# Flamingo two-layer kernel: routing-weight hand-off through DRAM, credits on the down-projection handshake, and vector-engine ordering waits

A Trainium2 kernel in raw Bass, reviewed for correctness before it was run.

## The reference

~~~python
import numpy as np
import jax
import jax.numpy as jnp
def _softmax(x, axis=-1):
    return jax.nn.softmax(x, axis=axis)
def _gelu(x):
    return jax.nn.gelu(x, approximate=True)
def _silu(x):
    return jax.nn.silu(x)
def _sigmoid(x):
    return jax.nn.sigmoid(x)
def _layernorm(x, axis=-1, eps=1e-05):
    m = jnp.mean(x, axis=axis, keepdims=True)
    v = jnp.var(x, axis=axis, keepdims=True)
    return (x - m) / jnp.sqrt(v + eps)
def _scatter_add(tgt, idx, src, axis=0):
    return tgt.at[idx].add(src)
def _segment_sum(src, seg, n):
    return jax.ops.segment_sum(src, seg, n)
kernel_name = 'mk_flamingo_gated_d2_seqx_r8_6593bd'
def setup_inputs(seed: int=0):
    np.random.seed(seed)
    _w = jnp.asarray
    def _rec_inputs():
        import jax
        import jax.numpy as jnp
        _rk = jax.random.key(seed)
        x = -0.000125 + 0.9999 * jax.random.normal(jax.random.fold_in(_rk, 1), (8, 128, 256), jnp.float32)
        _lenS = 128 - jax.random.randint(jax.random.fold_in(_rk, 7), (8,), 0, max(1, 128 // 4) + 1, jnp.int32)
        _lenS2 = 128 - jax.random.randint(jax.random.fold_in(_rk, 8), (8,), 0, max(1, 128 // 4) + 1, jnp.int32)
        _ctx_2048P = jax.random.normal(jax.random.fold_in(_rk, 11), (8, 16, 256), jnp.float32)
        _ctx_2048c = jax.random.dirichlet(jax.random.fold_in(_rk, 511), 0.3 * jnp.ones((16,), jnp.float32), (8, 128))
        _ctx_2048t = jnp.einsum('bsk,bkd->bsd', _ctx_2048c, _ctx_2048P)
        _ctx_2048t = _ctx_2048t * jax.lax.rsqrt(jnp.mean(jnp.square(_ctx_2048t)) + 1e-12) * 0.953939
        ctx_2048 = -0.000514642 + 1.00011 * (_ctx_2048t + 0.3 * jax.random.normal(jax.random.fold_in(_rk, 611), (8, 128, 256), jnp.float32))
        _validS = jnp.arange(128)[None, :] < _lenS[:, None]
        _validS2 = jnp.arange(128)[None, :] < _lenS2[:, None]
        _causal = jnp.tril(jnp.ones((128, 128), dtype=bool))
        mask_BxS2_bk0 = jnp.logical_not(jnp.broadcast_to(_validS2[:, :], (8, 128)))
        _g = jax.random.normal(jax.random.fold_in(_rk, 9001), (2, 2), jnp.float32)
        _g = jnp.sign(_g) * jnp.maximum(jnp.abs(_g), 1.0) + (_g == 0) * 1.0
        g_xattn = _g[0]
        g_ffn = _g[1]
        return (x, ctx_2048, mask_BxS2_bk0, g_xattn, g_ffn)
    x, ctx_2048, mask_BxS2_bk0, g_xattn, g_ffn = _rec_inputs()
    def _L0_xattn_setup():
        import jax, jax.numpy as jnp
        import numpy as np
        key = jax.random.key(seed)
        k1, k2, k3 = jax.random.split(key, 3)
        B, S, D, M = (8, 256, 256, 128)
        hidden_states = jax.random.normal(k1, (B, S, D), dtype=jnp.float32)
        memory_tokens = jax.random.normal(k2, (B, M, D), dtype=jnp.float32)
        memory_mask = jax.random.randint(k3, (B, M), 0, 2).astype(jnp.bool_)
        return {'hidden_states': hidden_states, 'memory_tokens': memory_tokens, 'memory_mask': memory_mask}
    _L0_xattn_all = _L0_xattn_setup()
    _L0_xattn_in = {k: v for k, v in _L0_xattn_all.items() if k in ()}
    del _L0_xattn_all
    def _L0_ffn_setup():
        import jax, jax.numpy as jnp
        import numpy as np
        B, S, D, F, E, K = (2, 256, 256, 1024, 8, 2)
        key = jax.random.key(seed)
        k0, k1, k2, k3 = jax.random.split(key, 4)
        scale = lambda k, shape, fan_in: jax.random.normal(k, shape, jnp.float32) * fan_in ** (-0.5)
        return {'inputs': jax.random.normal(k0, (B, S, D), jnp.float32), 'gate_w': scale(k1, (D, E), D), 'gate_b': jnp.zeros((E,), jnp.float32), 'w1': scale(k2, (E, D, F), D), 'b1': jnp.zeros((E, F), jnp.float32), 'w2': scale(k3, (E, F, D), F), 'b2': jnp.zeros((E, D), jnp.float32)}
    _L0_ffn_all = _L0_ffn_setup()
    _L0_ffn_in = {k: v for k, v in _L0_ffn_all.items() if k in ('gate_w', 'gate_b', 'w1', 'b1', 'w2', 'b2')}
    del _L0_ffn_all
    def _L1_xattn_setup():
        import jax, jax.numpy as jnp
        import numpy as np
        from math import sqrt
        key = jax.random.key(seed)
        kq, kk, kv = jax.random.split(key, 3)
        B, D, N = (8, 128, 256)
        Q = jax.random.normal(kq, (B, D, N), dtype=jnp.float32)
        K = jax.random.normal(kk, (B, D, N), dtype=jnp.float32)
        V = jax.random.normal(kv, (B, D, N), dtype=jnp.float32)
        return {'Q': Q, 'K': K, 'V': V}
    _L1_xattn_all = _L1_xattn_setup()
    _L1_xattn_in = {k: v for k, v in _L1_xattn_all.items() if k in ()}
    del _L1_xattn_all
    def _L1_ffn_setup():
        import jax, jax.numpy as jnp
        import numpy as np
        B, S, H = (2, 64, 256)
        E, I, K = (64, 176, 6)
        NS = 2
        SH_I = I * NS
        key = jax.random.key(seed)
        ks = jax.random.split(key, 6)
        s = 0.02
        return {'hidden_states': jax.random.normal(ks[0], (B, S, H), jnp.float32), 'gate_w': jax.random.normal(ks[1], (E, H), jnp.float32) * s, 'experts_w1': jax.random.normal(ks[2], (E, I, H), jnp.float32) * s, 'experts_w2': jax.random.normal(ks[3], (E, H, I), jnp.float32) * s, 'shared_gate_up': jax.random.normal(ks[4], (2 * SH_I, H), jnp.float32) * s, 'shared_down': jax.random.normal(ks[5], (H, SH_I), jnp.float32) * s}
    _L1_ffn_all = _L1_ffn_setup()
    _L1_ffn_in = {k: v for k, v in _L1_ffn_all.items() if k in ('gate_w', 'experts_w1', 'experts_w2', 'shared_gate_up', 'shared_down')}
    del _L1_ffn_all
    return {'x': x, 'ctx_2048': ctx_2048, 'mask_BxS2_bk0': mask_BxS2_bk0, 'g_xattn': g_xattn, 'g_ffn': g_ffn, 'L0_ffn_gate_w': _L0_ffn_in['gate_w'], 'L0_ffn_gate_b': _L0_ffn_in['gate_b'], 'L0_ffn_w1': _L0_ffn_in['w1'], 'L0_ffn_b1': _L0_ffn_in['b1'], 'L0_ffn_w2': _L0_ffn_in['w2'], 'L0_ffn_b2': _L0_ffn_in['b2'], 'L1_ffn_gate_w': _L1_ffn_in['gate_w'], 'L1_ffn_experts_w1': _L1_ffn_in['experts_w1'], 'L1_ffn_experts_w2': _L1_ffn_in['experts_w2'], 'L1_ffn_shared_gate_up': _L1_ffn_in['shared_gate_up'], 'L1_ffn_shared_down': _L1_ffn_in['shared_down']}
def reference(x, ctx_2048, mask_BxS2_bk0, g_xattn, g_ffn, L0_ffn_gate_w, L0_ffn_gate_b, L0_ffn_w1, L0_ffn_b1, L0_ffn_w2, L0_ffn_b2, L1_ffn_gate_w, L1_ffn_experts_w1, L1_ffn_experts_w2, L1_ffn_shared_gate_up, L1_ffn_shared_down):
    import jax
    import jax.numpy as jnp
    def _L0_xattn_ref(hidden_states, memory_tokens, memory_mask):
        import jax, jax.numpy as jnp
        import numpy as np
        B, S, D = hidden_states.shape
        scale = 1.0 / jnp.sqrt(jnp.asarray(D, hidden_states.dtype))
        scores = jnp.einsum('bsd,bmd->bsm', hidden_states, memory_tokens) * scale
        neg_inf = jnp.asarray(-1e+30, scores.dtype)
        scores = jnp.where(memory_mask[:, None, :], scores, neg_inf)
        attn = jax.nn.softmax(scores, axis=-1)
        readout = jnp.einsum('bsm,bmd->bsd', attn, memory_tokens)
        valid_b = jnp.any(memory_mask, axis=-1)
        out = jnp.where(valid_b[:, None, None], readout, jnp.zeros_like(readout))
        return out
    def _L0_ffn_ref(inputs, gate_w, gate_b, w1, b1, w2, b2):
        import jax, jax.numpy as jnp
        import numpy as np
        B, S, D, F, E, K = (2, 256, 256, 1024, 8, 2)
        x = inputs.reshape(-1, inputs.shape[-1])
        n = x.shape[0]
        gate_probs = jax.nn.softmax(x @ gate_w + gate_b, axis=-1)
        weights, selected = jax.lax.top_k(gate_probs, K)
        weights = weights / jnp.sum(weights, axis=-1, keepdims=True)
        comb = jnp.zeros((n, E), x.dtype).at[jnp.arange(n)[:, None], selected].set(weights)
        h = jax.nn.gelu(jnp.einsum('nd,edf->enf', x, w1) + b1[:, None, :])
        expert_out = jnp.einsum('enf,efd->end', h, w2) + b2[:, None, :]
        out = jnp.einsum('ne,end->nd', comb, expert_out)
        return out.reshape(inputs.shape[:-1] + (out.shape[-1],))
    def _L1_xattn_ref(Q, K, V):
        import jax, jax.numpy as jnp
        import numpy as np
        from math import sqrt
        dk = Q.shape[1]
        x = jnp.einsum('bdn,bdm->bnm', Q, K) / sqrt(dk)
        score = jax.nn.sigmoid(x)
        out = jnp.einsum('bvn,bnm->bvm', V, score)
        return out
    def _L1_ffn_ref(hidden_states, gate_w, experts_w1, experts_w2, shared_gate_up, shared_down):
        import jax, jax.numpy as jnp
        import numpy as np
        B, S, H = (2, 64, 256)
        E, I, K = (64, 176, 6)
        NS = 2
        SH_I = I * NS
        orig_shape = hidden_states.shape
        x = hidden_states.reshape(-1, orig_shape[-1])
        router_logits = x @ gate_w.T
        probs = jax.nn.softmax(router_logits, axis=-1)
        topk_w, topk_idx = jax.lax.top_k(probs, K)
        topk_w = topk_w / jnp.sum(topk_w, axis=-1, keepdims=True)
        combine = jnp.sum(jax.nn.one_hot(topk_idx, E, dtype=x.dtype) * topk_w[..., None], axis=1)
        h = jax.nn.silu(jnp.einsum('th,eih->tei', x, experts_w1))
        y = jnp.einsum('tei,ehi->teh', h, experts_w2)
        routed_out = jnp.einsum('teh,te->th', y, combine)
        gu = x @ shared_gate_up.T
        g, u = jnp.split(gu, 2, axis=-1)
        shared_out = jax.nn.silu(g) * u @ shared_down.T
        return (routed_out + shared_out).reshape(orig_shape)
    x = x + jnp.tanh(g_xattn[0]) * _L0_xattn_ref(_layernorm(x, axis=-1), ctx_2048, mask_BxS2_bk0)
    x = x + jnp.tanh(g_ffn[0]) * _L0_ffn_ref(_layernorm(x, axis=-1), L0_ffn_gate_w, L0_ffn_gate_b, L0_ffn_w1, L0_ffn_b1, L0_ffn_w2, L0_ffn_b2)
    x = x + jnp.tanh(g_xattn[1]) * _L1_xattn_ref(_layernorm(x, axis=-1), ctx_2048, ctx_2048)
    x = x + jnp.tanh(g_ffn[1]) * _L1_ffn_ref(_layernorm(x, axis=-1), L1_ffn_gate_w, L1_ffn_experts_w1, L1_ffn_experts_w2, L1_ffn_shared_gate_up, L1_ffn_shared_down)
    return x
_drawn_inputs = setup_inputs
def setup_inputs(seed=0):
    import zlib
    import numpy as np
    out = dict(_drawn_inputs(seed))
    spreads = {'g_ffn': (-1.0, 0.6),
     'L0_ffn_gate_b': (0.0, 0.71),
     'L0_ffn_b1': (0.0, 0.8),
     'L0_ffn_b2': (0.0, 0.684)}
    factors = {'L1_ffn_gate_w': 8.0,
     'L1_ffn_experts_w1': 8.0,
     'L1_ffn_experts_w2': 8.0,
     'L1_ffn_shared_gate_up': 8.0,
     'L1_ffn_shared_down': 8.0}
    for name, (base, spread) in spreads.items():
        noise = np.random.default_rng([zlib.crc32(name.encode()), seed]).standard_normal(out[name].shape)
        drawn = base * np.exp(spread * noise) if base else spread * noise
        out[name] = jnp.asarray(drawn.astype(out[name].dtype))
    for name, factor in factors.items():
        out[name] = (out[name] * factor).astype(out[name].dtype)
    return out
~~~

## The kernel before

This version failed with a data race:

~~~text
RaceCondition: Single-core race (core 0)
WRITE(rstd) without proper synchronization with prior op READ(rstd) which is DVE instruction #23, but this WRITE is only synchronized with DVE instructions through #22.
Prior Instruction I-2948 : DVE TensorScalarPtr wait:S[vec]>=4 out=[dt.float32@xn_set:[[2048, 128], [1, 256]]] in=[dt.float32@xs_set:[[2048, 128], [1, 256]], dt.float32@mean_var_set:[[16, 128], [1, 1]], dt.float32@rstd_set:[[8, 128], [1, 1]]] op0=AluOpType.subtract reverse0=False op1=AluOpType.mult reverse1=False apply_transpose=False is_tensor_scalar_addr=False is_scalar_tensor_tensor=False is_tensor_tensor_scan=False negate_second_output=False  update:S[xn_ready]++1
Current Instruction I-2956 : DVE Memset out=[dt.float32@rstd_set:[[8, 2], [1, 1]]] mode=Const constant=1065353216  update:S[vec]++1
  F
~~~

~~~python
import concourse.bass as bass
from concourse import mybir
from contextlib import ExitStack
F32 = mybir.dt.float32
F32R = mybir.dt.float32r
U8 = mybir.dt.uint8
ALU = mybir.AluOpType
ACT = mybir.ActivationFunctionType
AX_X = mybir.AxisListType.X
P = 128
B, S, D = 8, 128, 256
KD = D // P
TOK = B * S
HALF = TOK // 2
PAIRS = B // 2
E0, F0, TOP0 = 8, 1024, 2
E1, I1, TOP1, SH1 = 64, 176, 6, 352
EPS = 1e-5
NEG = -1e30
ROUNDS = 8
CH0 = F0 // P
EPR0 = E0 // ROUNDS
EPR1 = E1 // ROUNDS
CH1 = EPR1 * I1 // P
SHC = -(-SH1 // P)
SLOTS = CH1
STEPS0, STEPSH, STEPS1 = 2 * CH0 * ROUNDS, 2 * SHC, 2 * CH1 * ROUNDS
BASE_SH = STEPS0
BASE1 = STEPS0 + STEPSH
LAST = STEPS0 + STEPSH + STEPS1
WB_SH = CH0 * ROUNDS
WB1 = WB_SH + 2 * SHC
CREDIT = 2
def loads_before(layer, slot):
    if layer == 0:
        return 0
    return (ROUNDS if slot < CH0 else 0) + (1 if slot < 2 * SHC else 0)
def flamingo_kernel(nc, x, ctx, ctx_t, mask, g_xattn, g_ffn, gate0, gate0_b, w0, b1, b2,
                    gate1, w1, w_shared, sel_rows, out):
    comb_rows = nc.dram_tensor("comb_rows", (2, 2, E1, TOK), F32).ap()
    with ExitStack() as stack:
        def sb(name, shape, dt=F32):
            return stack.enter_context(nc.sbuf_tensor(name, shape, dt))
        def sem(name):
            return stack.enter_context(nc.semaphore(name))
        xs = sb("xs", [P, B, D])
        xn = sb("xn", [P, B, D])
        xn_t = sb("xn_t", [P, KD, TOK])
        xt_hi = sb("xt_hi", [P, KD, TOK], F32R)
        xt_lo = sb("xt_lo", [P, KD, TOK], F32R)
        ctx_sb = sb("ctx_sb", [P, B, D])
        ctx_tsb = sb("ctx_tsb", [P, B, KD, S])
        mask_sb = sb("mask_sb", [P, B, S], U8)
        ident = sb("ident", [P, P])
        gains = sb("gains", [P, 4])
        tanh_g = sb("tanh_g", [P, 4])
        valid_u8 = sb("valid_u8", [P, B])
        row_max = sb("row_max", [P, B])
        neg_max = sb("neg_max", [P, B])
        row_sum = sb("row_sum", [P, B])
        row_inv = sb("row_inv", [P, B])
        row_gain = sb("row_gain", [P, B])
        stats = sb("stats", [P, B, 6])
        mean_var = sb("mean_var", [P, B, 2])
        std = sb("std", [P, B])
        rstd = sb("rstd", [P, B])
        gate_sb = [sb("gate0_sb", [P, KD, E0]), sb("gate1_sb", [P, KD, E1])]
        gate_b_sb = sb("gate_b_sb", [P, E0])
        b1_sb = sb("b1_sb", [P, WB_SH])
        b1_round = sb("b1_round", [P, CH0])
        b2_sb = sb("b2_sb", [E0, D])
        sel_f = sb("sel_f", [2 * EPR1, CH1, P])
        sel = sb("sel", [2 * EPR1, CH1, P], F32R)
        ones2 = sb("ones2", [2, P], F32R)
        stage = sb("stage", [P, SLOTS, 2 * D])
        w_hi = sb("w_hi", [P, SLOTS, 2 * D], F32R)
        w_lo = sb("w_lo", [P, SLOTS, 2 * D], F32R)
        act_out = sb("act_out", [P, 2, HALF])
        hid = sb("hid", [P, 2, HALF])
        hid_hi = sb("hid_hi", [P, 2, HALF], F32R)
        hid_lo = sb("hid_lo", [P, 2, HALF], F32R)
        y_t = sb("y_t", [P, KD, TOK])
        masked = y_t[:, 0, :].rearrange("p (b s) -> p b s", b=B)
        probs = y_t[:, 1, :].rearrange("p (b s) -> p b s", b=B)
        probs_t = hid[:].rearrange("p h (b s) -> p (h b) s", s=S)
        score1 = act_out
        logit = sb("logit", [P, B * E1])
        expo = sb("expo", [P, B * E1])
        pext = [sb("pext0", [P, B, E0 + 8 - TOP0]), sb("pext1", [P, B, E1 + 8 - TOP1])]
        prep = [sb("prep0", [P, B, E0 + 8 - TOP0]), sb("prep1", [P, B, E1 + 8 - TOP1])]
        top8 = sb("top8", [P, B, 8])
        comb = sb("comb", [P, B, E1])
        comb_t = sb("comb_t", [E0, TOK])
        comb_hi = sb("comb_hi", [E1, TOK], F32R)
        comb_lo = sb("comb_lo", [E1, TOK], F32R)
        comb_next = sb("comb_next", [2 * EPR1, TOK])
        comb_cur = sb("comb_cur", [2 * EPR1, TOK], F32R)
        zero = sb("zero", [P, 1])
        scratch = sb("scratch", [P, 4])
        ps_h = [stack.enter_context(nc.psum_tensor(f"ps_h{i}", [P, HALF], F32)) for i in range(2)]
        ps_c = [stack.enter_context(nc.psum_tensor(f"ps_c{i}", [P, HALF], F32)) for i in range(2)]
        ps_o = [stack.enter_context(nc.psum_tensor(f"ps_o{i}", [P, HALF], F32)) for i in range(4)]
        ps_t = ps_h + ps_c
        x_in, ctx_in, ctx_t_in, small_in, sel_in = (sem(n) for n in ("x_in", "ctx_in", "ctx_t_in", "small_in", "sel_in"))
        const_ready = sem("const_ready")
        vec = sem("vec")
        gains_ready, var_ready, std_ready, xn_ready = (sem(n) for n in ("gains_ready", "var_ready", "std_ready", "xn_ready"))
        xn_turned, xn_t_ready, xt_hi_ready, xt_lo_ready = (sem(n) for n in ("xn_turned", "xn_t_ready", "xt_hi_ready", "xt_lo_ready"))
        score0_ready, max_ready, probs_ready, probs_turned, probs_t_ready, read0_ready = (
            sem(n) for n in ("score0_ready", "max_ready", "probs_ready", "probs_turned", "probs_t_ready", "read0_ready"))
        score1_done, score1_ready, read1_ready, read1_used = (sem(n) for n in ("score1_done", "score1_ready", "read1_ready", "read1_used"))
        logits_done, shifted_ready, expo_ready, comb_ready, comb_turned, comb_t_ready, comb_split, comb_out = (
            sem(n) for n in ("logits_done", "shifted_ready", "expo_ready", "comb_ready", "comb_turned", "comb_t_ready", "comb_split", "comb_out"))
        w_in = [sem(f"w_in{t}") for t in range(SLOTS)]
        w_split, comb_in, comb_copied = sem("w_split"), sem("comb_in"), sem("comb_copied")
        up_done, sel_done, act_done, mult_done, hi_done, lo_done, down_done = (
            sem(n) for n in ("up_done", "sel_done", "act_done", "mult_done", "hi_done", "lo_done", "down_done"))
        y_ready_act, y_ready_dve, y_turned, out_ready, stored = (
            sem(n) for n in ("y_ready_act", "y_ready_dve", "y_turned", "out_ready", "stored"))
        split_hi, bias_ready = sem("split_hi"), sem("bias_ready")
        block = stack.enter_context(nc.Block())
        @block.sync
        def _(sp):
            for q in range(4):
                sp.dma_start(xs[:, 2 * q:2 * q + 2, :], x[2 * q:2 * q + 2].rearrange("b s d -> s b d")).then_inc(x_in, 16)
            sp.dma_start(ctx_tsb[:], ctx_t).then_inc(ctx_t_in, 16)
            sp.dma_start(ctx_sb[:], ctx.rearrange("b s d -> s b d")).then_inc(ctx_in, 16)
            for dst, src in ((gate_sb[0][:], gate0), (gate_sb[1][:], gate1), (gate_b_sb[:], gate0_b.partition_broadcast(P)),
                             (b1_sb[:], b1), (b2_sb[:], b2)):
                sp.dma_start(dst, src).then_inc(small_in, 16)
            sp.dma_start(sel_f[:], sel_rows).then_inc(sel_in, 16)
            def load_weights(source, layer, i, t, block_no):
                if block_no is not None:
                    sp.wait_ge(w_split, block_no + 1)
                sp.dma_start(stage[:, t, :], source[i, t]).then_inc(w_in[t], 16)
            def load_comb(layer, n, source_round, epr):
                if n is not None:
                    sp.wait_ge(comb_copied, n)
                for half in range(2):
                    sp.dma_start(comb_next[half * epr:(half + 1) * epr, :],
                                 comb_rows[layer, half].rearrange("(r e) t -> r e t", e=epr)[source_round]
                                 ).then_inc(comb_in, 16)
            w0_v = w0.rearrange("(i t) p n -> i t p n", t=CH0)
            w1_v = w1.rearrange("(i t) p n -> i t p n", t=CH1)
            for t in range(CH0):
                load_weights(w0_v, 0, 0, t, None)
            sp.wait_ge(comb_out, 32)
            load_comb(0, None, 0, EPR0)
            with sp.Fori(1, ROUNDS) as i:
                for t in range(CH0):
                    load_weights(w0_v, 0, i, t, (i - 1) * CH0 + t)
                    if t == 0:
                        load_comb(0, i, i, EPR0)
            for j in range(2 * SHC):
                sp.wait_ge(w_split, (ROUNDS - 1) * CH0 + j + 1)
                sp.dma_start(stage[:, j, :], w_shared[j]).then_inc(w_in[j], 16)
            for t in list(range(2 * SHC, CH1)) + list(range(2 * SHC)):
                before = WB_SH + t if t < 2 * SHC else ((ROUNDS - 1) * CH0 + t if t < CH0 else None)
                load_weights(w1_v, 1, 0, t, before)
            sp.wait_ge(comb_out, 64)
            load_comb(1, ROUNDS, 0, EPR1)
            with sp.Fori(1, ROUNDS) as i:
                for t in range(CH1):
                    load_weights(w1_v, 1, i, t, (i - 1) * CH1 + t + WB1)
                    if t == 0:
                        load_comb(1, i + ROUNDS, i, EPR1)
            for q in range(PAIRS):
                sp.wait_ge(out_ready, PAIRS + q + 1)
                sp.dma_start(out[2 * q:2 * q + 2].rearrange("b s d -> s b d"), xs[:, 2 * q:2 * q + 2, :]).then_inc(stored, 16)
            sp.wait_ge(stored, 16 * PAIRS)
        @block.gpsimd
        def _(pool):
            pool.memset(zero[:], 0.0).then_inc(const_ready, 1)
            pool.memset(ident[:], 0.0).then_inc(const_ready, 1)
            pool.wait_ge(const_ready, 2)
            pool.affine_select(out=ident[:], in_=ident[:], compare_op=ALU.not_equal, fill=1.0, base=0,
                               pattern=[[-1, P]], channel_multiplier=1).then_inc(const_ready, 1)
            pool.memset(scratch[:, 0:1], 0.0).then_inc(act_done, CREDIT)
            pool.memset(scratch[:, 1:2], 0.0).then_inc(mult_done, CREDIT)
            pool.memset(scratch[:, 2:3], 0.0).then_inc(down_done, CREDIT)
            def split(t, loads, block_no, free_after):
                pool.wait_ge(w_in[t], 16 * loads)
                if free_after is not None:
                    pool.wait_ge(down_done, free_after)
                pool.tensor_tensor(w_hi[:, t, :], stage[:, t, :], zero[:].broadcast_to([P, 2 * D]), ALU.add).then_inc(split_hi, 1)
                pool.wait_ge(split_hi, block_no + 1)
                pool.tensor_tensor(w_lo[:, t, :], stage[:, t, :], w_hi[:, t, :].bitcast(F32), ALU.subtract
                                   ).then_inc(w_split, 1)
            def after_step(step):
                return step + 1 + CREDIT
            for t in range(CH0):
                split(t, 1, t, None)
            with pool.Fori(1, ROUNDS) as i:
                for t in range(CH0):
                    split(t, i + 1, i * CH0 + t, (i - 1) * (2 * CH0) + after_step(2 * t + 1))
            for j in range(2 * SHC):
                split(j, ROUNDS + 1, WB_SH + j, after_step(2 * ((ROUNDS - 1) * CH0 + j) + 1))
            for n, t in enumerate(range(CH1)):
                if t < 2 * SHC:
                    free = after_step(BASE_SH + 2 * (t % SHC) + 1)
                elif t < CH0:
                    free = after_step(2 * ((ROUNDS - 1) * CH0 + t) + 1)
                else:
                    free = None
                split(t, loads_before(1, t) + 1, WB1 + t, free)
            with pool.Fori(1, ROUNDS) as i:
                for t in range(CH1):
                    split(t, i + (loads_before(1, t) + 1), i * CH1 + (WB1 + t),
                          (i - 1) * (2 * CH1) + after_step(BASE1 + 2 * t + 1))
        @block.tensor
        def _(pe):
            def turn_norm(n):
                for q in range(PAIRS):
                    for b in (2 * q, 2 * q + 1):
                        pe.wait_ge(xn_ready, (0, 1, 3)[n] * B + b + 1)
                        for k in range(KD):
                            m = nc.tensor.transpose(ps_t[q][:, k * 2 * S + (b % 2) * S:k * 2 * S + (b % 2 + 1) * S],
                                                    xn[:, b, k * P:(k + 1) * P], ident[:])
                    m.then_inc(xn_turned, 1)
            def three(dst, w, w_cols, moving, m_cols, start, stop):
                (hi_w, lo_w), (hi_m, lo_m) = w, moving
                nc.tensor.matmul(dst, w_cols(hi_w), m_cols(hi_m), start=start, stop=False)
                nc.tensor.matmul(dst, w_cols(hi_w), m_cols(lo_m), start=False, stop=False)
                return nc.tensor.matmul(dst, w_cols(lo_w), m_cols(hi_m), start=False, stop=stop)
            def up(dst, t, half, first_col):
                for k in range(KD):
                    m = three(dst, (w_hi, w_lo), lambda w: w[:, t, first_col + k * P:first_col + (k + 1) * P],
                              (xt_hi, xt_lo), lambda v: v[:, k, half * HALF:(half + 1) * HALF], k == 0, k == KD - 1)
                return m
            def down(t, half, start, stop):
                for d in range(KD):
                    m = three(ps_o[2 * d + half][:], (w_hi, w_lo), lambda w: w[:, t, D + d * P:D + (d + 1) * P],
                              (hid_hi, hid_lo), lambda v: v[:, half, :], start, stop)
                m.then_inc(down_done, 1)
            def up_step(half, t, step, block_no):
                if half == 0:
                    pe.wait_ge(w_split, block_no + 1)
                pe.wait_ge(act_done, step + 1)
                up(ps_h[half][:], t, half, 0).then_inc(up_done, 1)
            def select(half, lhs, rounds_copied, rows):
                pe.wait_ge(comb_copied, rounds_copied)
                nc.tensor.matmul(ps_c[half][:], lhs, comb_cur[0:rows, half * HALF:(half + 1) * HALF],
                                 start=True, stop=True).then_inc(sel_done, 1)
            def round_steps(layer, i, last):
                chunks = CH0 if layer == 0 else CH1
                base = 0 if layer == 0 else BASE1
                wbase = 0 if layer == 0 else WB1
                steps = 2 * chunks
                for s in range(steps):
                    ahead = s + 2
                    wrap = ahead >= steps
                    t, half = (ahead % steps) // 2, s % 2
                    if not (last and wrap):
                        up_step(half, t, i * steps + (base + ahead), i * chunks + (wbase + ahead // 2))
                    pe.wait_ge(lo_done, i * steps + (base + s + 1))
                    down(s // 2, half, False, last and s >= steps - 2)
                    if last and wrap:
                        continue
                    if layer == 1:
                        select(half, sel[:, t, :], i + (ROUNDS + 1 + (1 if wrap else 0)), 2 * EPR1)
                    elif t == 0:
                        select(half, ones2[:], i + 2, 2 * EPR0)
            def rounds(layer):
                base, wbase = (0, 0) if layer == 0 else (BASE1, WB1)
                for half in range(2):
                    up_step(half, 0, base + half, wbase)
                    if layer == 0:
                        select(half, ones2[:], 1, 2 * EPR0)
                    else:
                        select(half, sel[:, 0, :], ROUNDS + 1, 2 * EPR1)
                with pe.Fori(0, ROUNDS - 1) as i:
                    round_steps(layer, i, False)
                round_steps(layer, ROUNDS - 1, True)
            def router(layer):
                experts = (E0, E1)[layer]
                for b in range(B):
                    pe.wait_ge(xn_t_ready, PAIRS * (layer + 1) + b // 2 + 1)
                    for k in range(KD):
                        m = nc.tensor.matmul(ps_o[0][:, b * experts:(b + 1) * experts],
                                             xn_t[:, k, b * S:(b + 1) * S], gate_sb[layer][:, k, :],
                                             start=(k == 0), stop=(k == KD - 1))
                m.then_inc(logits_done, 1)
                pe.wait_ge(comb_ready, layer + 1)
                for b in range(B):
                    m = nc.tensor.transpose(ps_o[1 + b // 4][0:experts, (b % 4) * S:(b % 4 + 1) * S],
                                            comb[:, b, 0:experts], ident[:])
                m.then_inc(comb_turned, 1)
            def read1(b):
                pe.wait_ge(score1_ready, b + 1)
                for k in range(KD):
                    m = nc.tensor.matmul(ps_o[b // 2][:, (b % 2) * D:(b % 2 + 1) * D], ctx_tsb[:, b, k, :],
                                         score1[:, b % 2, k * D:(k + 1) * D], start=(k == 0), stop=(k == KD - 1))
                m.then_inc(read1_ready, 1)
            def turn_output(layer):
                pe.wait_ge(y_ready_act, 2 * (layer + 1))
                pe.wait_ge(y_ready_dve, 2 * (layer + 1))
                for b in range(B):
                    for d in range(KD):
                        m = nc.tensor.transpose(ps_t[b // 2][:, (b % 2) * D + d * P:(b % 2) * D + (d + 1) * P],
                                                y_t[:, d, b * S:(b + 1) * S], ident[:])
                    if b % 2:
                        m.then_inc(y_turned, 1)
            pe.wait_ge(const_ready, 3)
            turn_norm(0)
            pe.wait_ge(ctx_t_in, 16)
            for b in range(B):
                pe.wait_ge(xn_t_ready, b // 2 + 1)
                for k in range(KD):
                    m = nc.tensor.matmul(ps_o[b // 4][:, (b % 4) * S:(b % 4 + 1) * S], xn_t[:, k, b * S:(b + 1) * S],
                                         ctx_tsb[:, b, k, :], start=(k == 0), stop=(k == KD - 1))
                if b % 4 == 3:
                    m.then_inc(score0_ready, 1)
            for b in range(B):
                pe.wait_ge(probs_ready, b + 1)
                m = nc.tensor.transpose(ps_o[2 + b // 4][:, (b % 4) * S:(b % 4 + 1) * S], probs[:, b, :], ident[:])
                if b % 4 == 3:
                    m.then_inc(probs_turned, 1)
            pe.wait_ge(ctx_in, 16)
            for b in range(B):
                pe.wait_ge(probs_t_ready, b // 4 + 1)
                nc.tensor.matmul(ps_t[b // 2][:, (b % 2) * D:(b % 2 + 1) * D], probs_t[:, b, :], ctx_sb[:, b, :],
                                 start=True, stop=True).then_inc(read0_ready, 1)
            turn_norm(1)
            router(0)
            pe.wait_ge(comb_t_ready, 2)
            pe.wait_ge(comb_split, 1)
            for d in range(KD):
                for half in range(2):
                    nc.tensor.matmul(ps_o[2 * d + half][:], b2_sb[:, d * P:(d + 1) * P],
                                     comb_t[:, half * HALF:(half + 1) * HALF], start=True, stop=False)
            pe.wait_ge(xt_hi_ready, PAIRS)
            pe.wait_ge(xt_lo_ready, PAIRS)
            rounds(0)
            turn_output(0)
            for b in range(B):
                pe.wait_ge(xn_ready, 2 * B + b + 1)
                if b >= 4:
                    pe.wait_ge(score1_ready, b - 3)
                for k in range(KD):
                    m = nc.tensor.matmul(ps_t[b % 4][:, k * D:(k + 1) * D], xn[:, b, k * P:(k + 1) * P],
                                         ctx_sb[:, b, :], start=True, stop=True)
                m.then_inc(score1_done, 1)
                if b >= 1:
                    read1(b - 1)
            read1(B - 1)
            turn_norm(2)
            router(1)
            pe.wait_ge(comb_split, 2)
            pe.wait_ge(xt_hi_ready, 2 * PAIRS)
            pe.wait_ge(xt_lo_ready, 2 * PAIRS)
            for s in range(STEPSH + 2):
                if s < STEPSH:
                    up_step(s % 2, s // 2, BASE_SH + s, WB_SH + SHC + s // 2)
                if s >= 2:
                    pe.wait_ge(lo_done, BASE_SH + s - 1)
                    down((s - 2) // 2, s % 2, s < 4, False)
                if s < STEPSH:
                    up(ps_c[s % 2][:], SHC + s // 2, s % 2, 0).then_inc(sel_done, 1)
            rounds(1)
            turn_output(1)
        @block.scalar
        def _(act):
            def root(n):
                act.wait_ge(var_ready, n + 1)
                nc.scalar.activation(std[:], mean_var[:, :, 1], ACT.Sqrt).then_inc(std_ready, 1)
            def take_turned(n):
                for q in range(PAIRS):
                    act.wait_ge(xn_turned, PAIRS * n + q + 1)
                    nc.scalar.activation(xn_t[:, :, q * 2 * S:(q + 1) * 2 * S],
                                         ps_t[q][:].rearrange("p (k t) -> p k t", k=KD), ACT.Copy).then_inc(xn_t_ready, 1)
                    if n > 0:
                        act.wait_ge(xn_t_ready, PAIRS * n + q + 1)
                        nc.scalar.activation(xt_hi[:, :, q * 2 * S:(q + 1) * 2 * S],
                                             xn_t[:, :, q * 2 * S:(q + 1) * 2 * S], ACT.Copy).then_inc(xt_hi_ready, 1)
            def router(layer):
                act.wait_ge(shifted_ready, layer + 1)
                n = B * (E0, E1)[layer]
                nc.scalar.activation(expo[:, 0:n], logit[:, 0:n], ACT.Exp).then_inc(expo_ready, 1)
            def step(half, step_no, func, bias):
                act.wait_ge(up_done, step_no + 1)
                act.wait_ge(mult_done, step_no + 1)
                nc.scalar.activation(act_out[:, half, :], ps_h[half][:], func, bias=bias).then_inc(act_done, 1)
                act.wait_ge(mult_done, step_no + 1 + CREDIT)
                act.wait_ge(down_done, step_no + 1)
                nc.scalar.activation(hid_hi[:, half, :], hid[:, half, :], ACT.Copy).then_inc(hi_done, 1)
            def outputs(layer):
                for half in range(2):
                    act.wait_ge(down_done, (STEPS0, LAST)[layer] + CREDIT)
                    nc.scalar.activation(y_t[:, 0, half * HALF:(half + 1) * HALF], ps_o[half][:], ACT.Copy,
                                         scale=tanh_g[:, 2 + layer:3 + layer]).then_inc(y_ready_act, 1)
            act.dma_start(mask_sb[:], mask.partition_broadcast(P)).then_inc(small_in, 16)
            act.dma_start(gains[:, 0:2], g_xattn.partition_broadcast(P)).then_inc(small_in, 16)
            act.dma_start(gains[:, 2:4], g_ffn.partition_broadcast(P)).then_inc(small_in, 16)
            root(0)
            act.wait_ge(small_in, 16 * 8)
            nc.scalar.activation(tanh_g[:], gains[:], ACT.Tanh).then_inc(gains_ready, 1)
            take_turned(0)
            for b in range(B):
                act.wait_ge(max_ready, b // 4 + 1)
                nc.scalar.activation(probs[:, b, :], masked[:, b, :], ACT.Exp, bias=neg_max[:, b:b + 1],
                                     scale=float(D) ** -0.5, accum_out=row_sum[:, b:b + 1]).then_inc(probs_ready, 1)
            for g in range(2):
                act.wait_ge(probs_turned, g + 1)
                nc.scalar.activation(probs_t[:, 4 * g:4 * g + 4, :].rearrange("p b s -> p (b s)"), ps_o[2 + g][:],
                                     ACT.Copy).then_inc(probs_t_ready, 1)
            root(1)
            take_turned(1)
            router(0)
            act.wait_ge(comb_turned, 1)
            act.wait_ge(comb_split, 1)
            for g in range(2):
                nc.scalar.activation(comb_t[:, g * HALF:(g + 1) * HALF], ps_o[1 + g][0:E0, :], ACT.Copy
                                     ).then_inc(comb_t_ready, 1)
            with act.Fori(0, ROUNDS) as i:
                nc.scalar.activation(b1_round[:], b1_sb[:, bass.ds(i * CH0, CH0)], ACT.Copy).then_inc(bias_ready, 1)
                act.wait_ge(bias_ready, i + 1)
                for s in range(2 * CH0):
                    step(s % 2, i * (2 * CH0) + s, ACT.Gelu_apprx_tanh, b1_round[:, s // 2:s // 2 + 1])
            outputs(0)
            root(2)
            for b in range(B):
                act.wait_ge(score1_done, b + 1)
                if b >= 2:
                    act.wait_ge(read1_ready, b - 1)
                nc.scalar.activation(score1[:, b % 2, :], ps_t[b % 4][:], ACT.Sigmoid, scale=float(S) ** -0.5
                                     ).then_inc(score1_ready, 1)
            root(3)
            take_turned(2)
            router(1)
            for s in range(STEPSH):
                step(s % 2, BASE_SH + s, ACT.Silu, 0.0)
            with act.Fori(0, ROUNDS) as i:
                for s in range(2 * CH1):
                    step(s % 2, i * (2 * CH1) + (BASE1 + s), ACT.Silu, 0.0)
            outputs(1)
        @block.vector
        def _(dve):
            count = [0]
            def link(ins):
                count[0] += 1
                ins.then_inc(vec, 1)
                dve.wait_ge(vec, count[0])
            def layernorm(n):
                for b in range(B):
                    if n == 0 and b % 2 == 0:
                        dve.wait_ge(x_in, 16 * PAIRS)
                    m = nc.vector.bn_stats(stats[:, b, :], xs[:, b, :])
                link(m)
                for b in range(B):
                    m = nc.vector.bn_aggr(mean_var[:, b, :], stats[:, b, :])
                link(m)
                nc.vector.tensor_scalar(mean_var[:, :, 1], mean_var[:, :, 1], EPS, None, ALU.add).then_inc(var_ready, 1)
                dve.wait_ge(std_ready, n + 1)
                link(nc.vector.reciprocal(rstd[:], std[:]))
                for b in range(B):
                    nc.vector.tensor_scalar(xn[:, b, :], xs[:, b, :], mean_var[:, b, 0:1], rstd[:, b:b + 1],
                                            ALU.subtract, ALU.mult).then_inc(xn_ready, 1)
            def lower_half(n):
                for q in range(PAIRS):
                    dve.wait_ge(xt_hi_ready, PAIRS * n + q + 1)
                    cols = slice(q * 2 * S, (q + 1) * 2 * S)
                    nc.vector.tensor_tensor(xt_lo[:, :, cols], xn_t[:, :, cols], xt_hi[:, :, cols].bitcast(F32),
                                            ALU.subtract).then_inc(xt_lo_ready, 1)
            def over(v, n):
                return v.unsqueeze(2).broadcast_to([P, B, n])
            def router(layer):
                experts, top = ((E0, TOP0), (E1, TOP1))[layer]
                lg = logit[:, 0:B * experts].rearrange("p (b e) -> p b e", b=B)
                ex = expo[:, 0:B * experts].rearrange("p (b e) -> p b e", b=B)
                raw = ps_o[0][:, 0:B * experts].rearrange("p (b e) -> p b e", b=B)
                pe_, pr = pext[layer], prep[layer]
                dve.wait_ge(logits_done, layer + 1)
                if layer == 0:
                    link(nc.vector.tensor_tensor(lg, raw, gate_b_sb[:].unsqueeze(1).broadcast_to([P, B, E0]), ALU.add))
                else:
                    link(nc.vector.tensor_copy(lg, raw))
                link(nc.vector.tensor_reduce(row_max[:], lg, AX_X, ALU.max))
                nc.vector.tensor_tensor(lg, lg, over(row_max[:], experts), ALU.subtract).then_inc(shifted_ready, 1)
                dve.wait_ge(expo_ready, layer + 1)
                link(nc.vector.tensor_reduce(row_sum[:], ex, AX_X, ALU.add))
                link(nc.vector.reciprocal(row_inv[:], row_sum[:]))
                link(nc.vector.tensor_tensor(pe_[:, :, 0:experts], ex, over(row_inv[:], experts), ALU.mult))
                for b in range(B):
                    m = nc.vector.max(top8[:, b, :], pe_[:, b, 0:experts])
                link(m)
                link(nc.vector.memset(top8[:, :, top:8], -1.0))
                for b in range(B):
                    m = nc.vector.match_replace(pr[:, b, :], top8[:, b, :], pe_[:, b, :], 0.0)
                link(m)
                link(nc.vector.tensor_reduce(row_sum[:], top8[:, :, 0:top], AX_X, ALU.add))
                link(nc.vector.reciprocal(row_inv[:], row_sum[:]))
                link(nc.vector.tensor_tensor(ex, pe_[:, :, 0:experts], pr[:, :, 0:experts], ALU.subtract))
                nc.vector.tensor_tensor(comb[:, :, 0:experts], ex, over(row_inv[:], experts), ALU.mult
                                        ).then_inc(comb_ready, 1)
                dve.wait_ge(comb_turned, layer + 1)
                for g in range(2):
                    cols = slice(g * HALF, (g + 1) * HALF)
                    bank = ps_o[1 + g][0:experts, :]
                    link(nc.vector.tensor_copy(comb_hi[0:experts, cols], bank))
                    m = nc.vector.tensor_tensor(comb_lo[0:experts, cols], bank, comb_hi[0:experts, cols].bitcast(F32),
                                                ALU.subtract)
                m.then_inc(comb_split, 1)
            def copy_comb(n, rows):
                dve.wait_ge(comb_in, n)
                nc.vector.tensor_copy(comb_cur[0:rows, :], comb_next[0:rows, :]).then_inc(comb_copied, 1)
            def step(half, step_no, sel_no):
                dve.wait_ge(act_done, step_no + 1 + CREDIT)
                if sel_no is not None:
                    dve.wait_ge(sel_done, sel_no)
                nc.vector.tensor_tensor(hid[:, half, :], ps_c[half][:], act_out[:, half, :], ALU.mult).then_inc(mult_done, 1)
                dve.wait_ge(hi_done, step_no + 1)
                nc.vector.tensor_tensor(hid_lo[:, half, :], hid[:, half, :], hid_hi[:, half, :].bitcast(F32),
                                        ALU.subtract).then_inc(lo_done, 1)
            def outputs(layer):
                for half in range(2):
                    dve.wait_ge(down_done, (STEPS0, LAST)[layer] + CREDIT)
                    nc.vector.tensor_scalar(y_t[:, 1, half * HALF:(half + 1) * HALF], ps_o[2 + half][:],
                                            tanh_g[:, 2 + layer:3 + layer], None, ALU.mult).then_inc(y_ready_dve, 1)
                for q in range(PAIRS):
                    dve.wait_ge(y_turned, PAIRS * layer + q + 1)
                    pair = xs[:, 2 * q:2 * q + 2, :].rearrange("p b d -> p (b d)")
                    m = nc.vector.tensor_tensor(pair, ps_t[q][:], pair, ALU.add)
                    m.then_inc(out_ready, 1)
                dve.wait_ge(out_ready, PAIRS * (layer + 1))
            nc.vector.memset(masked, NEG)
            nc.vector.memset(pext[0][:], -1.0)
            nc.vector.memset(pext[1][:], -1.0)
            link(nc.vector.memset(stats[:], 0.0))
            layernorm(0)
            link(nc.vector.memset(rstd[0:2, 0:1], 1.0))
            nc.vector.tensor_copy(ones2[:], rstd[0:2, 0:1].broadcast_to([2, P]))
            dve.wait_ge(sel_in, 16)
            link(nc.vector.tensor_copy(sel[:], sel_f[:]))
            dve.wait_ge(small_in, 16 * 8)
            link(nc.vector.tensor_reduce(valid_u8[:], mask_sb[:], AX_X, ALU.max))
            for g in range(2):
                dve.wait_ge(score0_ready, g + 1)
                part = masked[:, 4 * g:4 * g + 4, :]
                link(nc.vector.copy_predicated(part, mask_sb[:, 4 * g:4 * g + 4, :],
                                               ps_o[g][:].rearrange("p (b s) -> p b s", b=4)))
                link(nc.vector.tensor_reduce(row_max[:, 4 * g:4 * g + 4], part, AX_X, ALU.max))
                nc.vector.tensor_scalar(neg_max[:, 4 * g:4 * g + 4], row_max[:, 4 * g:4 * g + 4], -float(D) ** -0.5, None,
                                        ALU.mult).then_inc(max_ready, 1)
            dve.wait_ge(probs_ready, B)
            link(nc.vector.reciprocal(row_inv[:], row_sum[:]))
            dve.wait_ge(gains_ready, 1)
            link(nc.vector.scalar_tensor_tensor(row_gain[:], row_inv[:], tanh_g[:, 0:1], valid_u8[:], ALU.mult, ALU.mult))
            for b in range(B):
                dve.wait_ge(read0_ready, b + 1)
                m = nc.vector.scalar_tensor_tensor(xs[:, b, :], ps_t[b // 2][:, (b % 2) * D:(b % 2 + 1) * D],
                                                   row_gain[:, b:b + 1], xs[:, b, :], ALU.mult, ALU.add)
            link(m)
            layernorm(1)
            lower_half(0)
            router(0)
            with dve.Fori(0, ROUNDS) as i:
                copy_comb(i * 32 + 32, 2 * EPR0)
                for s in range(2 * CH0):
                    step(s % 2, i * (2 * CH0) + s, i * 2 + (s + 1) if s < 2 else None)
            outputs(0)
            layernorm(2)
            for b in range(B):
                dve.wait_ge(read1_ready, b + 1)
                m = nc.vector.scalar_tensor_tensor(xs[:, b, :], ps_o[b // 2][:, (b % 2) * D:(b % 2 + 1) * D],
                                                   tanh_g[:, 1:2], xs[:, b, :], ALU.mult, ALU.add)
            link(m)
            layernorm(3)
            lower_half(1)
            router(1)
            for s in range(STEPSH):
                step(s % 2, BASE_SH + s, 2 * ROUNDS + s + 1)
            with dve.Fori(0, ROUNDS) as i:
                copy_comb(i * 32 + (ROUNDS + 1) * 32, 2 * EPR1)
                for s in range(2 * CH1):
                    step(s % 2, i * (2 * CH1) + (BASE1 + s), i * (2 * CH1) + (2 * ROUNDS + STEPSH + s + 1))
            outputs(1)
def kernel(**inputs):
    import numpy as np
    import concourse.bacc as bacc
    from concourse.bass_utils import run_bass_kernel_spmd
    a = {k: np.ascontiguousarray(v) for k, v in inputs.items()}
    def up_layout(rows):
        return rows.reshape(-1, P, KD, P).transpose(0, 3, 2, 1).reshape(-1, P, D)
    def padded(rows):
        return np.concatenate([rows, np.zeros((SHC * P - rows.shape[0], rows.shape[1]), rows.dtype)])
    gu = a["L1_ffn_shared_gate_up"]
    down = padded(a["L1_ffn_shared_down"].T).reshape(SHC, P, D)
    sel_rows = np.zeros((2, EPR1, CH1 * P), np.float32)
    sel_rows[:, np.arange(CH1 * P) // I1, np.arange(CH1 * P)] = 1.0
    arrays = {
        "x": a["x"],
        "ctx": a["ctx_2048"],
        "ctx_t": a["ctx_2048"].reshape(B, S, KD, P).transpose(3, 0, 2, 1),
        "mask": a["mask_BxS2_bk0"],
        "g_xattn": a["g_xattn"],
        "g_ffn": a["g_ffn"],
        "gate0": a["L0_ffn_gate_w"].reshape(KD, P, E0).transpose(1, 0, 2),
        "gate0_b": a["L0_ffn_gate_b"],
        "w0": np.concatenate([up_layout(a["L0_ffn_w1"].transpose(0, 2, 1).reshape(E0 * F0, D)),
                              a["L0_ffn_w2"].reshape(-1, P, D)], axis=2),
        "b1": a["L0_ffn_b1"].reshape(-1, P).T,
        "b2": a["L0_ffn_b2"],
        "gate1": a["L1_ffn_gate_w"].reshape(E1, KD, P).transpose(2, 1, 0),
        "w1": np.concatenate([up_layout(a["L1_ffn_experts_w1"].reshape(E1 * I1, D)),
                              a["L1_ffn_experts_w2"].transpose(0, 2, 1).reshape(-1, P, D)], axis=2),
        "w_shared": np.concatenate([np.concatenate([up_layout(padded(gu[:SH1])), down], axis=2),
                                    np.concatenate([up_layout(padded(gu[SH1:])), np.zeros_like(down)], axis=2)]),
        "sel_rows": sel_rows.reshape(2 * EPR1, CH1, P),
    }
    nc = bacc.Bacc("TRN2", target_bir_lowering=False, num_devices=1)
    args = {}
    for name, v in arrays.items():
        arrays[name] = v = np.ascontiguousarray(v)
        args[name] = nc.dram_tensor(f"in_{name}", v.shape, mybir.dt.from_np(v.dtype), kind="ExternalInput").ap()
    out = nc.dram_tensor("out_x", (B, S, D), F32, kind="ExternalOutput").ap()
    flamingo_kernel(nc, **args, out=out)
    r = run_bass_kernel_spmd(nc, [{f"in_{k}": v for k, v in arrays.items()}], core_ids=[0])
    return r.results[0]["out_x"]
~~~

## The change

The change orders vector-engine phases that touch the same tiles by adding waits at the end of the layer norm, the low-half split and the router, and it gives the ones vector its own source tile `ones_f`. It stores the split routing weights to `comb_rows` from the scalar queue, so the sync engine can load each round's rows. It also gives `lo_done` the same two-step credit as `act_done`, `mult_done` and `down_done`. The vector engine can then wait for the low-half read of `hid` from two steps back before overwriting it.

~~~diff
--- before.py
+++ after.py
@@ -70,8 +70,9 @@
         b1_round = sb("b1_round", [P, CH0])
         b2_sb = sb("b2_sb", [E0, D])
         sel_f = sb("sel_f", [2 * EPR1, CH1, P])
         sel = sb("sel", [2 * EPR1, CH1, P], F32R)
+        ones_f = sb("ones_f", [2, P])
         ones2 = sb("ones2", [2, P], F32R)
         stage = sb("stage", [P, SLOTS, 2 * D])
         w_hi = sb("w_hi", [P, SLOTS, 2 * D], F32R)
         w_lo = sb("w_lo", [P, SLOTS, 2 * D], F32R)
@@ -177,8 +178,9 @@
                                pattern=[[-1, P]], channel_multiplier=1).then_inc(const_ready, 1)
             pool.memset(scratch[:, 0:1], 0.0).then_inc(act_done, CREDIT)
             pool.memset(scratch[:, 1:2], 0.0).then_inc(mult_done, CREDIT)
             pool.memset(scratch[:, 2:3], 0.0).then_inc(down_done, CREDIT)
+            pool.memset(scratch[:, 3:4], 0.0).then_inc(lo_done, CREDIT)
             def split(t, loads, block_no, free_after):
                 pool.wait_ge(w_in[t], 16 * loads)
                 if free_after is not None:
                     pool.wait_ge(down_done, free_after)
@@ -251,9 +253,9 @@
                     wrap = ahead >= steps
                     t, half = (ahead % steps) // 2, s % 2
                     if not (last and wrap):
                         up_step(half, t, i * steps + (base + ahead), i * chunks + (wbase + ahead // 2))
-                    pe.wait_ge(lo_done, i * steps + (base + s + 1))
+                    pe.wait_ge(lo_done, i * steps + (base + s + 1 + CREDIT))
                     down(s // 2, half, False, last and s >= steps - 2)
                     if last and wrap:
                         continue
                     if layer == 1:
@@ -351,9 +353,9 @@
             for s in range(STEPSH + 2):
                 if s < STEPSH:
                     up_step(s % 2, s // 2, BASE_SH + s, WB_SH + SHC + s // 2)
                 if s >= 2:
-                    pe.wait_ge(lo_done, BASE_SH + s - 1)
+                    pe.wait_ge(lo_done, BASE_SH + s - 1 + CREDIT)
                     down((s - 2) // 2, s % 2, s < 4, False)
                 if s < STEPSH:
                     up(ps_c[s % 2][:], SHC + s // 2, s % 2, 0).then_inc(sel_done, 1)
             rounds(1)
@@ -375,8 +377,12 @@
             def router(layer):
                 act.wait_ge(shifted_ready, layer + 1)
                 n = B * (E0, E1)[layer]
                 nc.scalar.activation(expo[:, 0:n], logit[:, 0:n], ACT.Exp).then_inc(expo_ready, 1)
+                act.wait_ge(comb_split, layer + 1)
+                for half, rows in enumerate((comb_hi, comb_lo)):
+                    act.dma_start(comb_rows[layer, half, 0:(E0, E1)[layer], :], rows[0:(E0, E1)[layer], :].bitcast(F32)
+                                  ).then_inc(comb_out, 16)
             def step(half, step_no, func, bias):
                 act.wait_ge(up_done, step_no + 1)
                 act.wait_ge(mult_done, step_no + 1)
                 nc.scalar.activation(act_out[:, half, :], ps_h[half][:], func, bias=bias).then_inc(act_done, 1)
@@ -405,10 +411,8 @@
                                      ACT.Copy).then_inc(probs_t_ready, 1)
             root(1)
             take_turned(1)
             router(0)
-            act.wait_ge(comb_turned, 1)
-            act.wait_ge(comb_split, 1)
             for g in range(2):
                 nc.scalar.activation(comb_t[:, g * HALF:(g + 1) * HALF], ps_o[1 + g][0:E0, :], ACT.Copy
                                      ).then_inc(comb_t_ready, 1)
             with act.Fori(0, ROUNDS) as i:
@@ -454,14 +458,16 @@
                 link(nc.vector.reciprocal(rstd[:], std[:]))
                 for b in range(B):
                     nc.vector.tensor_scalar(xn[:, b, :], xs[:, b, :], mean_var[:, b, 0:1], rstd[:, b:b + 1],
                                             ALU.subtract, ALU.mult).then_inc(xn_ready, 1)
+                dve.wait_ge(xn_ready, B * (n + 1))
             def lower_half(n):
                 for q in range(PAIRS):
                     dve.wait_ge(xt_hi_ready, PAIRS * n + q + 1)
                     cols = slice(q * 2 * S, (q + 1) * 2 * S)
                     nc.vector.tensor_tensor(xt_lo[:, :, cols], xn_t[:, :, cols], xt_hi[:, :, cols].bitcast(F32),
                                             ALU.subtract).then_inc(xt_lo_ready, 1)
+                dve.wait_ge(xt_lo_ready, PAIRS * (n + 1))
             def over(v, n):
                 return v.unsqueeze(2).broadcast_to([P, B, n])
             def router(layer):
                 experts, top = ((E0, TOP0), (E1, TOP1))[layer]
@@ -499,15 +505,17 @@
                     link(nc.vector.tensor_copy(comb_hi[0:experts, cols], bank))
                     m = nc.vector.tensor_tensor(comb_lo[0:experts, cols], bank, comb_hi[0:experts, cols].bitcast(F32),
                                                 ALU.subtract)
                 m.then_inc(comb_split, 1)
+                dve.wait_ge(comb_split, layer + 1)
             def copy_comb(n, rows):
                 dve.wait_ge(comb_in, n)
                 nc.vector.tensor_copy(comb_cur[0:rows, :], comb_next[0:rows, :]).then_inc(comb_copied, 1)
             def step(half, step_no, sel_no):
                 dve.wait_ge(act_done, step_no + 1 + CREDIT)
                 if sel_no is not None:
                     dve.wait_ge(sel_done, sel_no)
+                dve.wait_ge(lo_done, step_no + 1)
                 nc.vector.tensor_tensor(hid[:, half, :], ps_c[half][:], act_out[:, half, :], ALU.mult).then_inc(mult_done, 1)
                 dve.wait_ge(hi_done, step_no + 1)
                 nc.vector.tensor_tensor(hid_lo[:, half, :], hid[:, half, :], hid_hi[:, half, :].bitcast(F32),
                                         ALU.subtract).then_inc(lo_done, 1)
@@ -526,10 +534,10 @@
             nc.vector.memset(pext[0][:], -1.0)
             nc.vector.memset(pext[1][:], -1.0)
             link(nc.vector.memset(stats[:], 0.0))
             layernorm(0)
-            link(nc.vector.memset(rstd[0:2, 0:1], 1.0))
-            nc.vector.tensor_copy(ones2[:], rstd[0:2, 0:1].broadcast_to([2, P]))
+            link(nc.vector.memset(ones_f[:], 1.0))
+            nc.vector.tensor_copy(ones2[:], ones_f[:])
             dve.wait_ge(sel_in, 16)
             link(nc.vector.tensor_copy(sel[:], sel_f[:]))
             dve.wait_ge(small_in, 16 * 8)
             link(nc.vector.tensor_reduce(valid_u8[:], mask_sb[:], AX_X, ALU.max))
~~~

## The check

The check is the build for the chip, then a run in the instruction-level simulator with its race detector on. The run must end, and the outputs must be finite and agree with the reference within bounds. The ways it can end:

A. it passes
B. a data race: two accesses to the same memory (SBUF, PSUM or DRAM) that nothing orders, a PSUM bank conflict among them
C. a semaphore race: a wait that different increments can meet, or an increment or clear that is not ordered with a wait and can change what the wait sees
D. deadlock or hang: instructions wait on each other for ever, whether the build finds the cycle, the simulator stops, or the run times out
E. NaN or inf turns up in an output or on the way
F. wrong values: finite, but they differ from the reference by more than the check allows
G. a read of memory that was never written or still holds another tile's data, or an access out of bounds
H. the build refuses the kernel: no space, an operand or instruction that the hardware rules do not allow, or a check of the builder such as low-precision accumulation
I. the chip stops the program with an error

## The review, before the run

Constants: CH0=8, CH1=11, SHC=3, STEPS0=128, STEPSH=6, STEPS1=176, BASE1=134, LAST=310.

**The reported race.** The memset now targets `ones_f`, so it no longer touches `rstd`. `dve.wait_ge(xn_ready, B * (n + 1))` also closes later hazards:
- `bn_aggr` rewriting `mean_var`.
- The reciprocal rewriting `rstd`.
- The read1 update rewriting `xs` after layernorm(2) read it.

`xn_ready` reaches 8, 16, 24 and 32. Safe.

**lo_done.**
- Pool adds 2. The vector engine's step s waits for s+1, so lo(s-2) has finished reading `hid[half]`.
- PE waits for s+1+2. In the shared loop, `BASE_SH + s - 1 + CREDIT` is step s-2 plus 1 plus 2. Both match.
- At step 0 only Pool's credit can satisfy the wait, so the increments do not compete.
- The ring act(s), mult(s), hi(s), lo(s), down(s) only looks back to earlier steps, such as mult(s-2), down(s-2) and lo(s-2). No cycle.

**comb_out.**
- ACT waits for `comb_split`, then two DMAs add 32 per layer. SP waits for 32 and 64.
- Layer 0 writes rows 0..7 and reads rows 0..7. Layer 1 writes and reads all 64.
- Router(1) rewrites `comb_hi` after a chain through `comb_out`, SP, `comb_in` and DVE.
- Dropping the `comb_turned` wait on ACT is harmless, because DVE took it before `comb_split`.

**Weights.**
- Load counts per slot are 8, then 9, then 10 for slots 0–5. They are 9 for slots 6–7 and 1 for slots 8–10.
- `after_step(2t+1)` is 2t+4, which is the credit plus 2t+2 downs. Matches.
- `split_hi` and `w_split` run over blocks 0..157 in order.

**Selects.**
- `sel_done` gets 16 in layer 0, 6 in the shared steps and 176 in layer 1. The vector waits agree.
- At the wrap, PE waits for `comb_copied` i+2 (layer 0) or i+10 (layer 1). DVE can finish its round without further PE work.
- `comb_cur` is rewritten only after every select of the round was waited for.

**Aliases.** `masked`/`probs` on `y_t`, `probs_t` on `hid` and `score1` on `act_out` are each ordered by read0_ready, mult_done, read1_ready or up_done.

**Space, numerics, initialisation.**
- SBUF use is about 193 KiB per partition, under roughly 208 KiB.
- The routers stay in plain fp32. The three-product split keeps the experts accurate.
- The -1 padding (6 and 2 columns) matches the -1 entries in `top8`.
- Fully masked rows get zero from `valid_u8`.
- No unwritten read found.

**PSUM banks.** Each `ps_*` tensor is exactly one 2 KiB bank. Most phases signal once per bank: turn_norm, score0, the probs transposes, the routers and turn_output. The step loop alternates whole banks.

Two phases do not. In the first readout, PE writes `ps_t[b // 2][:, (b % 2) * D:(b % 2 + 1) * D]` and signals `read0_ready` after every b. DVE starts on b=0 at `dve.wait_ge(read0_ready, b + 1)`.

At that moment PE goes straight on to b=1, writing columns 256..511 of the same bank on the same partitions. `probs_t_ready` already covers b=0..3, so nothing holds PE back. Nothing orders the b=1 write against the b=0 read in either direction.

The columns are disjoint, so no value is lost at byte level. The Trainium skill's PSUM page, however, says a TensorE write and a VectorE read on one bank and quadrant collide even at different columns, and that guards must be per bank.

read1 repeats the pattern on `ps_o[b // 2]`, with `read1_ready` raised per b. The earlier run stopped before either phase, so neither has been exercised.

The least trusted place is the read0 loop, then read1. If the detector compares PSUM accesses by bank, it stops there. If it compares bytes only, nothing else found would fail. One signal per pair of b, after the second write to the bank, would remove the doubt.

Chances: A 36%, B 51%, C 3%, D 3%, E 1%, F 3%, G 1%, H 1%, I 1%.

Forecast: B

## The result

The version failed with a data race.

~~~text
PsumBankConflict: PSUM bank conflict (core 0): DVE READ(ps_h0) and the earlier PE WRITE(ps_h0) both use PSUM bank 0, partitions 0-31, and nothing orders them: the earlier instruction is PE instruction #42 and engine DVE is only synchronized with PE instructions through #41. Two engines may not access one 2048-byte PSUM bank within the same 32-partition quadrant at the same time, reads included and whether or not their bytes overlap (here partitions 0-127 on PE and 0-127 on DVE): the bank is one single-ported RAM per partition and the hardware does not arbitrate. On trn2 the NEFF runs to completion and NRT reports TRAINIUM_NC_ERROR_TYPE_PSUM_COLLISION (NRT_EXEC_COMPLETED_WITH_ERR, code 1004), a colliding read can return corrupted data and a colliding Activation or DVE write is mostly dropped; measured for every pairing of a PE write, an Activation read or write and a DVE read or write in one block, clean across quadrants and across banks. Order the two with a semaphore wait, or put them on different banks. (neuron-cc's scheduler fences such pairs, in a pass concourse does not run; Tile serializes the accesses to each PSUM bank.)
Prior Instruction I-730 :  PE Matmult wait:S[probs_t_ready]>=1 out=[dt.float32@ps_h0_set+256:[[512, 128], [1, 256]]] in=[dt.float32@ctx_sb_set+256:[[2048, 128], [1, 256]], dt.float32@hid_set+128:[[1024, 128], [1, 128]]] start_tensor_calc=True stop_tensor_calc=True tile_size=(128, 128) tile_position=(0, 0)  update:S[read0_ready]++1
Current Instruction I-2982 : DVE TensorScalarPtr wait:S[read0_ready]>=1 out=[dt.float32@xs_set:[[2048, 128], [1, 256]]] in=[dt.float32@ps_h0_set:[[512, 128], [1, 256]], dt.float32@row_gain_set:[[8, 128], [1, 1]], dt.float32@xs_set:[[2048, 128], [1, 256]]] op0=AluOpType.mult reverse0=False op1=AluOpType.add reverse1=False apply_transpose=False is_tensor_scalar_addr=False is_scalar_tensor_tensor=True is_tensor_tensor_scan=False negate_second_output=False 
~~~

## The repair

A later version passed the same check. Against the failing version:

~~~diff
--- before.py
+++ after.py
@@ -554,7 +554,7 @@
             dve.wait_ge(gains_ready, 1)
             link(nc.vector.scalar_tensor_tensor(row_gain[:], row_inv[:], tanh_g[:, 0:1], valid_u8[:], ALU.mult, ALU.mult))
             for b in range(B):
-                dve.wait_ge(read0_ready, b + 1)
+                dve.wait_ge(read0_ready, 2 * (b // 2) + 2)
                 m = nc.vector.scalar_tensor_tensor(xs[:, b, :], ps_t[b // 2][:, (b % 2) * D:(b % 2 + 1) * D],
                                                    row_gain[:, b:b + 1], xs[:, b, :], ALU.mult, ALU.add)
             link(m)
@@ -568,7 +568,7 @@
             outputs(0)
             layernorm(2)
             for b in range(B):
-                dve.wait_ge(read1_ready, b + 1)
+                dve.wait_ge(read1_ready, 2 * (b // 2) + 2)
                 m = nc.vector.scalar_tensor_tensor(xs[:, b, :], ps_o[b // 2][:, (b % 2) * D:(b % 2 + 1) * D],
                                                    tanh_g[:, 1:2], xs[:, b, :], ALU.mult, ALU.add)
             link(m)
~~~

## Which parts matter

Each of these was run through the same check:

- only the part of the repair at lines 557 to 557 (from `dve.wait_ge(read0_ready, b + 1)`) of the failing version: failed with a data race ("PsumBankConflict: PSUM bank conflict (core 0): DVE READ(ps_o0) and the earlier PE WRITE(ps_o0) both use PSUM bank 4, partitions 0-31, and nothing orders them: the earlier instruction is PE instruction #1670 and engine DVE is only synchronized with PE instructions through #1666. Two engines may not access one 2048-byte PSUM bank within the same 32-partition quadrant at the same time, reads included and whether or not their bytes overlap (here partitions 0-127 on PE and 0-127 on DVE): the bank is one single-ported RAM per partition and the hardware does no")
- only the part of the repair at lines 571 to 571 (from `dve.wait_ge(read1_ready, b + 1)`) of the failing version: failed with a data race, as before

## Why

**The fault.** Two DVE loops start reading a PSUM bank while PE may still be writing the other half of that bank. The first is the readout of layer 0:

- PE writes `ps_t[b // 2][:, (b % 2) * D:(b % 2 + 1) * D]` and raises `read0_ready` after every b.
- DVE reads the same slice after `dve.wait_ge(read0_ready, b + 1)`.

A `ps_t` tensor has 512 fp32 columns, which is one 2 KiB bank. With `b // 2` as the index, b=0 and b=1 share `ps_h0`: columns 0..255 and 256..511, on all 128 partitions.

**Order of events.** Counting matmuls and transposes on PE:

- `turn_norm(0)` issues 16, which makes 16.
- The layer-0 scores issue 16, which makes 32.
- The probability transposes issue 8, which makes 40.
- The readout of b=0 is therefore #41 and that of b=1 is #42.

`probs_t_ready` of 1 covers b=0..3, so PE goes from #41 to #42 without a further hold. DVE at b=0 waits for `read0_ready` of 1, which #41 raises. It is thus synchronized through #41, as the message says. The message's PE output `ps_h0_set+256` is b=1, and its DVE input `ps_h0_set` is b=0. The bytes are disjoint, but the bank and its quadrants are the same.

**The second place.** `read1` has the same shape on `ps_o[b // 2]` with `read1_ready`. The run with only line 557 repaired names it on `ps_o0`: PE #1670 against a DVE that knows only #1666. The count agrees:

- Readout 0 ends at #48, `turn_norm(1)` at #64, `router(0)` at #88 and the bias matmuls at #92.
- `rounds(0)` adds 768 up, 768 down and 16 select matmuls, ending at #1644. `turn_output(0)` ends at #1660.
- Scores b=0 and b=1 end at #1664. `read1(0)` ends at #1666 and raises `read1_ready` to 1.
- Scores b=2 end at #1668, and `read1(1)` ends at #1670.

**The repair.** Both waits become `2 * (b // 2) + 2`, which gives 2, 2, 4, 4, 6, 6, 8, 8. DVE therefore reads a bank in these loops only after the writes for both values of b in that bank have completed. The last value equals the eight increments, and neither PE nor ACT waits for these DVE reads inside the two phases, so the later waits add no cycle.

This is a cure, because the read is now ordered after every PE write of that phase in its bank. The next PE writes to these banks come after DVE work that follows the reads. `turn_norm(1)` waits for `xn_ready` from layernorm(1), and `router(1)` waits behind layernorm(3).

Both lines are needed. Line 557 alone leaves the `ps_o0` conflict, and line 571 alone still fails with a data race as before. The rest of the earlier change (`ones_f`, the `lo_done` credit, the `comb_rows` stores and the phase-end waits) stays in the version that passes, so it did not cause this failure.

**Not settled.** The loops are the same in the version before the change, which stopped at the `rstd` memset before DVE reached them. Whether that version would have failed here too was not run.

## On a chip

The fault could do harm on a chip: the Trainium skill's page "PSUM — Partial Sum Buffer" reports that a TensorE write and a VectorE read on one bank and quadrant raise PSUM_COLLISION (status 1004) even at disjoint columns, with colliding reads mostly returning wrong data. That needs the two accesses to overlap in time. No chip run of this kernel is shown, but nothing in the code prevents the overlap.

## The review in hindsight

The review forecast B and named the exact pair. The deciding step was to set the granularity of the signal against that of the bank: PE "signals `read0_ready` after every b" and then "goes straight on to b=1, writing columns 256..511 of the same bank". Noticing that `probs_t_ready` already covers b=0..3 closed off any accidental ordering. It also named read1 as the second place, which the run with only line 557 repaired confirmed.

One flaw is in its suggested cure: "One signal per pair of b, after the second write to the bank, would remove the doubt." For read1, if that signal adds 1, the kernel would hang unless other waits change too (not run). ACT's score1 loop also uses this semaphore, through `act.wait_ge(read1_ready, b - 1)`. In code order, ACT at b=3 waits for `read1_ready` of 2 before it produces the fourth `score1_ready`. PE reaches `read1(3)` and waits for `score1_ready` of 4 before it could raise the second per-pair signal. ACT waits for PE and PE waits for ACT. The repair avoids this by leaving the increments alone and raising only the DVE waits.

## What to carry to other kernels

When several matmuls fill one PSUM bank and another engine drains it, make the drain wait for the last write to that bank, not for the write of its own columns; disjoint columns do not make the accesses safe. Check also that the next write to that bank waits for the drain. After finding one such loop, look for its twin, because a run stops at the first conflict and hides the next. Before changing how often a semaphore is raised, list every engine that waits on it. If one consumer's wait is raised instead, check that the producer does not wait for that consumer in between.
